# A change to a kernel

A Trainium2 kernel in raw Bass. Each change is traced through the code before it is run; then its result is given, and at the end why.

## The inputs

The reference program's inputs, by name, type and shape:

~~~text
x: float32 [4, 1024, 512]
ctx_1024: float32 [4, 64, 512]
fside_Bx16xSxS2_0: float32 [4, 16, 1024, 64]
L0_xattn_wq: float32 [512, 1024]
L0_xattn_bq: float32 [1024]
L0_xattn_wk: float32 [512, 1024]
L0_xattn_bk: float32 [1024]
L0_xattn_wv: float32 [512, 1024]
L0_xattn_bv: float32 [1024]
L0_xattn_wo: float32 [1024, 512]
L0_xattn_bo: float32 [512]
L0_xattn_ln_g: float32 [512]
L0_xattn_ln_b: float32 [512]
L1_xattn_ln1_g: float32 [512]
L1_xattn_ln1_b: float32 [512]
L1_xattn_ln2_g: float32 [512]
L1_xattn_ln2_b: float32 [512]
L1_xattn_ln3_g: float32 [512]
L1_xattn_ln3_b: float32 [512]
L1_xattn_a1_wq: float32 [512, 512]
L1_xattn_a1_wk: float32 [512, 512]
L1_xattn_a1_wv: float32 [512, 512]
L1_xattn_a1_wo: float32 [512, 512]
L1_xattn_a1_bo: float32 [512]
L1_xattn_a2_wq: float32 [512, 512]
L1_xattn_a2_wk: float32 [512, 512]
L1_xattn_a2_wv: float32 [512, 512]
L1_xattn_a2_wo: float32 [512, 512]
L1_xattn_a2_bo: float32 [512]
L1_xattn_ff_w1: float32 [512, 4096]
L1_xattn_ff_b1: float32 [4096]
L1_xattn_ff_w2: float32 [2048, 512]
L1_xattn_ff_b2: float32 [512]
L1_xattn_d_q1: float32 [1]
L1_xattn_d_k1: float32 [1]
L1_xattn_d_v1: float32 [1]
L1_xattn_d_w1: float32 [1]
L1_xattn_d_q2: float32 [1]
L1_xattn_d_k2: float32 [1]
L1_xattn_d_v2: float32 [1]
L1_xattn_d_w2: float32 [1]
~~~

## The kernel

This version passes the check below. Parts that the changes do not touch are left out, as marked.

~~~python
from contextlib import ExitStack
import concourse.bass as bass
from concourse import mybir
F32 = mybir.dt.float32
F32R = mybir.dt.float32r
BF16 = mybir.dt.bfloat16
FP16 = mybir.dt.float16
ALU = mybir.AluOpType
ACT = mybir.ActivationFunctionType
AX = mybir.AxisListType.X
P = 128
B, S, D = 4, 1024, 512
SC = 64
H = 16
DK0, DH = 64, 32
CH = 512
NC = S // CH
NT = CH // P
KT = D // P
PAIRS = H // 2
HG = H // 4
FF = 2048
FT = FF // P
KEYT = S // P
UNITS = HG * NT * 4
ROUND = 12582912.0
HALF = 1024.0
EPS0, EPS1 = 1e-6, 1e-5
Q_LOW, Q_HIGH = -128.0, 127.0
W_HIGH = 255.0
RAW, SPLIT = 2, 2
def weight_blocks():
    def whole(name, row, col):
        return (name, row, col, col + 256)
    blocks = [whole("k0", 0, 0), whole("k0", 0, 512), whole("v0", 0, 0), whole("v0", 0, 512),
              whole("k2", 0, 0), whole("v2", 0, 0)]
    for _ in range(NC):
        blocks += [whole("q0", 0, 0), whole("q0", 0, 512), whole("o0", 0, 0), whole("o0", 512, 0),
                   whole("q1", 0, 0), whole("k1", 0, 0), whole("v1", 0, 0)]
    for _ in range(NC):
        blocks += [whole("o1", 0, 0), whole("q2", 0, 0), whole("o2", 0, 0)]
        up = [("f1", 0, 256 * i, FF + 256 * i) for i in range(FF // 256)]
        down = [whole("f2", 512 * j, 0) for j in range(FF // 512)]
        blocks += up[0:4] + down[0:1] + up[4:6] + down[1:2] + up[6:8] + down[2:4]
    return blocks
BLOCKS = weight_blocks()
NBLK = len(BLOCKS)
A_BLK = 7
C_BLK = (NBLK - 6 - NC * A_BLK) // NC
FIRST_A = [6 + A_BLK * c for c in range(NC)]
LO_BY_DVE = (1, 2, 3, 4, 5, 6)
HI_BY_ACT = LO_BY_DVE + tuple(n + 4 for n in FIRST_A)
HI_NORM_DVE = (0, 1)
DOWN = (7, 10, 13, 14)
FIRST_C = [6 + NC * A_BLK + C_BLK * c for c in range(NC)]
def before(blocks, n):
    return n - sum(1 for i in blocks if i < n)
def bank_fills():
    fills = [("ctxT", 0), ("k0", 0, 1), ("k0", 1, 2), ("v0", 0, 3), ("k0T", 7), ("v0", 1, 4), ("k2", 5), ("v2", 6), ("k2T", 0)]
    for c in range(NC):
        fills += [("xT", c, k, k) for k in range(KT)]
        for m in range(PAIRS):
            fills += [("q0", c, m, m % 2), ("s0", c, m, 2 + m % 2), ("p0T", c, m, 4 + m % 2), ("c0", c, m, 6 + m % 2)]
        fills += [("o0", c, t, t) for t in range(NT)]
        fills += [("h1T", c, k, 4 + k) for k in range(KT)]
        fills += [("q1", c, m, m) for m in range(KT)]
        fills += [("k1", c, m, 4 + m) for m in range(KT)]
        fills += [("v1", c, t, t) for t in range(NT)]
    for c in range(NC):
        fills += [("s1", c, u, 2 * (u % 3)) for u in range(UNITS)]
        fills += [("p1T", c, u, 4 if u >= UNITS - 7 and u % 2 else 6) for u in range(UNITS)]
        fills += [("a1", c, g, 7) for g in range(HG)]
        fills += [("o1", c, t, t) for t in range(NT)]
        fills += [("h2T", c, k, 4 + k) for k in range(KT)]
        fills += [("q2", c, m, m) for m in range(KT)]
        for t in range(NT):
            fills += [("s2", c, t, 4 + 2 * (t % 2)), ("p2T", c, t, t % 2), ("a2", c, t, 2 + t % 2)]
        fills += [("o2", c, t, t) for t in range(NT)]
        fills += [("h3T", c, k, 4 + k) for k in range(KT)]
        for i in range(FT):
            fills += [("g", c, i, 4 + 2 * (i % 2)), ("a", c, i, 5 + 2 * (i % 2))]
        fills += [("f2", c, t, t) for t in range(NT)]
    place, count = {}, [0] * 8
    for *key, bank in fills:
        place[tuple(key)] = (bank, count[bank])
        count[bank] += 1
    return place, count
FILL, FILLS = bank_fills()
def tmp_order():
    order = []
    for c in range(NC):
        order += [("q0", c, m) for m in range(PAIRS)] + [("h1T", c, k) for k in range(KT)]
    for c in range(NC):
        for kind in ("a1", "h2T", "a2", "h3T"):
            order += [(kind, c, k) for k in range(4)]
    return {key: n for n, key in enumerate(order)}
TMP = tmp_order()
def norm_order():
    order = []
    for c in range(NC):
        for t in range(NT):
            order += [(2 * c, t), (2 * c + 1, t)]
    order += [(j, t) for j in range(2 * NC, 4 * NC) for t in range(NT)]
    return {key: n for n, key in enumerate(order)}
NORM = norm_order()
# ... lines 106 to 118 left out
BLOCK_END, PARTIALS = block_ends()
ORDER = {key: n for n, key in enumerate(FILL)}
EARLY = 2
N_CONST = 7 + 9 + 8
class Signal:
    def __init__(self, sem, per_batch, credit=0):
        self.sem, self.per_batch, self.credit = sem, per_batch, credit
    def at(self, b, k):
        assert k + self.credit >= 1
        return b * self.per_batch + (k + self.credit)
def build(nc, a, out):
    ctx = ExitStack()
    with ctx:
        def sb(name, shape, dt=F32):
            return ctx.enter_context(nc.sbuf_tensor(name, shape, dt))
        def sem(name):
            return ctx.enter_context(nc.semaphore(name))
        def signal(name, per_batch, credit=0):
            return Signal(sem(name), per_batch, credit)
        w_raw = [sb(f"w_raw{i}", [P, 4, 512]) for i in range(RAW)]
        w_hi = [sb(f"w_hi{i}", [P, 4, 512], F32R) for i in range(SPLIT)]
        w_lo = [sb(f"w_lo{i}", [P, 4, 512], F32R) for i in range(SPLIT)]
        x = sb("x", [P, NC * NT, D])
        q1 = sb("q1", [P, HG, S], BF16)
        k1 = sb("k1", [P, HG, S], BF16)
        v1 = sb("v1", [P, KEYT, D], BF16)
        ht_hi = sb("ht_hi", [P, KT, CH], F32R)
        ht_lo = sb("ht_lo", [P, KT, CH], F32R)
# ... lines 147 to 176 left out
        rr = [sb(f"row_scale{i}", [P, H]) for i in range(NT)]
        mx1 = sb("mx1", [P, 4])
        nb1 = sb("nb1", [P, 4])
        sum1 = sb("sum1", [P, 8])
        den1 = sb("den1", [P, 8])
        rec1 = sb("rec1", [P, 8])
        def scope(items):
            with ExitStack() as s:
                return [s.enter_context(nc.sbuf_tensor(n, sh, dt)) for n, sh, dt in items]
        _, z = scope([("pad_c0", [P, 2 * PAIRS, CH], F32), ("z", [P, NT, D], F32)])
        c0_hi, c0_lo, q0h0, q0h1, q0l0, q0l1, p0h0, p0h1, p0l0, p0l1, e00, e01, e02, e03, f0, f1 = scope(
            [("c0_hi", [P, PAIRS, CH], F32R), ("c0_lo", [P, PAIRS, CH], F32R)]
            + [(f"q0_{n}", [P, CH], F32R) for n in ("hi0", "hi1", "lo0", "lo1")]
            + [(f"p0_{n}", [P, CH], F32R) for n in ("hi0", "hi1", "lo0", "lo1")]
            + [(f"e0_{i}", [P, NT, 2, SC], F32) for i in range(4)]
# ... lines 192 to 194 left out
        NE, NH = 8, 4
# ... lines 196 to 206 left out
        (_, _, qt0, qt1) = scope([("pad_z", [P, NT, D], F32), ("pad_q2", [P, 12 * 1024 // 4], F32),
                                  ("qt0", [P, CH], F32), ("qt1", [P, CH], F32)])
        kv_tmp, qt = [kv_tmp0, kv_tmp1, kv_tmp2], [qt0, qt1]
        psum = ctx.enter_context(nc.psum_tensor("psum", [P, 8, 512], F32))
        waits_over = sem("waits_over")
        consts_loaded, consts_ready, ident_ready = sem("consts_loaded"), sem("consts_ready"), sem("ident_ready")
        raw_loaded = [signal(f"raw_loaded{i}", 32 * NBLK // RAW) for i in range(RAW)]
        w_split = signal("w_split", NBLK - len(LO_BY_DVE), 2)
        w_split_dve = signal("w_split_dve", len(LO_BY_DVE))
        w_hi_act = signal("w_hi_act", len(HI_BY_ACT))
        partial = signal("partial", PARTIALS, 1)
        w_hi_done = signal("w_hi_done", NBLK - len(HI_BY_ACT))
        ctx_loaded = signal("ctx_loaded", 16)
        x_loaded = [signal(f"x_loaded{c}", 16) for c in range(NC)]
        out_stored = [signal(f"out_stored{c}", 16, 16) for c in range(NC)]
        f_loaded = [signal(f"f_loaded{i}", 32 * NC * PAIRS // 2) for i in range(2)]
        filled = [signal(f"filled{i}", FILLS[i], 1) for i in range(8)]
        emptied = [signal(f"emptied{i}", FILLS[i], 1) for i in range(8)]
# ... lines 225 to 236 left out
        z_ready = signal("z_ready", NC * 3 * NT)
# ... lines 238 to 250 left out
        def bank(i):
            return psum[:, i, :]
        def wait_filled(eng, b, key):
            i, n = FILL[key]
            eng.wait_ge(filled[i].sem, filled[i].at(b, n + 1))
        def wait_emptied(eng, b, key):
            i, n = FILL[key]
            eng.wait_ge(emptied[i].sem, emptied[i].at(b, n + 1))
        def wait_block_split(eng, b, n):
            if n in LO_BY_DVE:
                eng.wait_ge(w_split_dve.sem, w_split_dve.at(b, LO_BY_DVE.index(n) + 1))
            else:
                eng.wait_ge(w_split.sem, w_split.at(b, before(LO_BY_DVE, n + 1)))
        def wait_block_used(eng, b, n):
            kind, *rest = BLOCK_END[n]
            back = 0 if n >= 0 else 1
            if kind == "partial":
                eng.wait_ge(partial.sem, partial.at(b, rest[0] + 1 - back * PARTIALS))
            else:
                i, m = FILL[BLOCK_END[n]]
                eng.wait_ge(filled[i].sem, filled[i].at(b, m + 1 - back * FILLS[i]))
        def wait_split(eng, b, key):
            eng.wait_ge(tmp_used.sem, tmp_used.at(b, TMP[key] + 1))
        def halves(row, c1, c2, w):
            src = a[w][row:row + 512]
            return [src[:, c1:c1 + 256].rearrange("(k p) n -> p k n", p=P),
                    src[:, c2:c2 + 256].rearrange("(k p) n -> p k n", p=P)]
        W_NAMES = {"q0": "L0_xattn_wq", "k0": "L0_xattn_wk", "v0": "L0_xattn_wv", "o0": "L0_xattn_wo",
                   "q1": "L1_xattn_a1_wq", "k1": "L1_xattn_a1_wk", "v1": "L1_xattn_a1_wv", "o1": "L1_xattn_a1_wo",
                   "q2": "L1_xattn_a2_wq", "k2": "L1_xattn_a2_wk", "v2": "L1_xattn_a2_wv", "o2": "L1_xattn_a2_wo",
                   "f1": "L1_xattn_ff_w1", "f2": "L1_xattn_ff_w2"}
        block = ctx.enter_context(nc.Block())
        @block.sync
        def _(sp):
            with sp.Fori(0, B) as b:
                def load_block(n):
                    wait_block_split(sp, b, n - RAW)
                    name, row, c1, c2 = BLOCKS[n]
                    for i, src in enumerate(halves(row, c1, c2, W_NAMES[name])):
                        sp.dma_start(w_raw[n % RAW][:, :, 256 * i:256 * i + 256], src).then_inc(raw_loaded[n % RAW].sem, 16)
                def load_bias(c, m):
                    n = c * PAIRS + m
                    if n >= 2:
                        wait_emptied(sp, b, ("s0", (n - 2) // PAIRS, (n - 2) % PAIRS))
                    for h in range(2):
                        src = a["fside"][bass.ds(b, 1), 2 * m + h, c * CH:(c + 1) * CH, :]
                        sp.dma_start(fbias[n % 2][:, :, h, :], src.rearrange("o (t p) s -> p (o t) s", p=P)
                                     ).then_inc(f_loaded[n % 2].sem, 16)
                def load_x(c):
                    sp.wait_ge(out_stored[c].sem, out_stored[c].at(b, 0))
                    sp.dma_start(x[:, c * NT:(c + 1) * NT, :],
                                 a["x"][bass.ds(b, 1), c * CH:(c + 1) * CH, :].rearrange("o (t p) d -> p (o t) d", p=P)
                                 ).then_inc(x_loaded[c].sem, 16)
                load_block(0)
                load_block(1)
                wait_block_used(sp, b, -2)
                sp.dma_start(ctx_sb[:], a["ctx"][bass.ds(b, 1)].rearrange("o s d -> (o s) d")).then_inc(ctx_loaded.sem, 16)
                load_x(0)
                for n in range(2, 6):
                    load_block(n)
                for c in range(NC):
                    n = FIRST_A[c]
                    load_block(n)
                    load_block(n + 1)
                    if c + 1 < NC:
                        load_x(c + 1)
                    for m in (0, 1, 2):
                        load_bias(c, m)
                    load_block(n + 2)
                    for m in (3, 4):
                        load_bias(c, m)
                    load_block(n + 3)
                    for m in (5, 6, 7):
                        load_bias(c, m)
                    for i in (4, 5, 6):
                        load_block(n + i)
                for n in range(FIRST_C[0], NBLK):
                    load_block(n)
            for c in range(NC):
                sp.wait_ge(out_stored[c].sem, 16 + 16 * B)
        @block.gpsimd
        def _(pool):
            pool.memset(ident[:], 0.0).then_inc(ident_ready, 1)
            pool.memset(mhalf[:], -0.5).then_inc(ident_ready, 1)
            pool.wait_ge(ident_ready, 2)
            pool.affine_select(out=ident[:], in_=ident[:], compare_op=ALU.not_equal, fill=1.0, base=0,
                               pattern=[[-1, P]], channel_multiplier=1).then_inc(ident_ready, 1)
            pool.sem_inc(w_split.sem, w_split.credit)
            with pool.Fori(0, B) as b:
                def split_hi(n):
                    pool.wait_ge(raw_loaded[n % RAW].sem, raw_loaded[n % RAW].at(b, 32 * (n // RAW + 1)))
                    wait_block_used(pool, b, n - SPLIT)
                    pool.sem_inc(waits_over, 1)
                    pool.tensor_scalar(w_hi[n % SPLIT][:], w_raw[n % RAW][:], 1.0, 0.0, ALU.mult, ALU.add
                                       ).then_inc(w_hi_done.sem, 1)
                def split_lo(n, k=slice(0, 4)):
                    if n in HI_BY_ACT:
                        pool.wait_ge(w_hi_act.sem, w_hi_act.at(b, HI_BY_ACT.index(n) + 1))
                        pool.sem_inc(waits_over, 1)
                    else:
                        pool.wait_ge(w_hi_done.sem, w_hi_done.at(b, before(HI_BY_ACT, n + 1)))
                    ins = pool.tensor_tensor(w_lo[n % SPLIT][:, k], w_raw[n % RAW][:, k], w_hi[n % SPLIT][:, k].bitcast(F32),
                                             ALU.subtract)
                    if k.stop == 4:
                        ins.then_inc(w_split.sem, 1)
                def split(n):
                    split_hi(n)
                    split_lo(n)
                def rsqrt(j, t):
                    pool.wait_ge(var_ready.sem, var_ready.at(b, NORM[j, t] + 1))
                    pool.tensor_tensor(rstd[:, t:t + 1], ve[:, t:t + 1], mhalf[:, t:t + 1], ALU.pow).then_inc(rstd_ready.sem, 1)
                def add_bias(c, bias):
                    xc = x[:, c * NT:(c + 1) * NT, :]
                    row = rows[bias][:].rearrange("p (o d) -> p o d", o=1).broadcast_to((P, NT, D))
                    pool.tensor_tensor(xc, xc, row, ALU.add).then_inc(bias_added.sem, 1)
                def wait_normalised(n):
                    pool.wait_ge(z_ready.sem, z_ready.at(b, n * NT))
                def scale_unit(c, u):
                    n = c * UNITS + u
                    pool.wait_ge(rec_ready.sem, rec_ready.at(b, n // 4 + 1))
                    if u >= NH:
                        wait_filled(pool, b, ("p1T", c, u - NH))
                    pool.sem_inc(waits_over, 1)
                    pool.tensor_scalar(w1[u % NH][:], e1[u % NE][:], rec1[:, u % 8:u % 8 + 1], HALF,
                                       ALU.mult, ALU.add).then_inc(w1_ready.sem, 1)
                split(0)
                for c in range(NC):
# ... lines 378 to 383 left out
                    for m in range(PAIRS):
                        n = c * PAIRS + m
                        pool.wait_ge(sum0_ready.sem, sum0_ready.at(b, n + 1))
                        pool.sem_inc(waits_over, 1)
                        e = e0[m % 4][:].rearrange("p t h s -> p (t h) s")
                        r = rr[m % 2][:, 0:2 * NT].rearrange("p (g o) -> p g o", o=1).broadcast_to((P, 2 * NT, SC))
                        pool.tensor_tensor(e, e, r, ALU.mult).then_inc(p0_ready.sem, 1)
                        if m in (2, 6):
                            split_hi(n0 + 2 + m // 4)
# ... lines 393 to 402 left out
                for c in range(NC):
# ... lines 404 to 417 left out
                    for t in range(NT):
                        pool.wait_ge(sum2_ready.sem, sum2_ready.at(b, c * NT + t + 1))
                        pool.sem_inc(waits_over, 1)
                        e = e2[t][:]
                        r = rr[t][:].rearrange("p (h o) -> p h o", o=1).broadcast_to((P, H, SC))
                        pool.tensor_tensor(e, e, r, ALU.mult).then_inc(scaled2.sem, 1)
                        pool.wait_ge(scaled2.sem, scaled2.at(b, c * NT + t + 1))
                        if t >= 2:
                            wait_filled(pool, b, ("p2T", c, t - 2))
                        pool.sem_inc(waits_over, 1)
                        pool.tensor_scalar(w2[t % 2][:], e.rearrange("p h s -> p (h s)"), 1.0, HALF, ALU.mult, ALU.add
                                           ).then_inc(w2_ready.sem, 1)
# ... lines 430 to 439 left out
        def _(act):
# ... lines 441 to 448 left out
                act.dma_start(delta[:, i:i + 1], a[n].partition_broadcast(P)).then_inc(consts_loaded, 16)
                n_const += 1
            assert n_const == N_CONST
            act.wait_ge(consts_ready, 1)
            act.sem_inc(out_stored[0].sem, 16)
            act.sem_inc(out_stored[1].sem, 16)
            with act.Fori(0, B) as b:
                def to_tmp(key, hi, view=lambda v: v, **kw):
                    n = TMP[key]
                    wait_filled(act, b, key)
                    act.wait_ge(tmp_used.sem, tmp_used.at(b, n + 1 - 2))
                    i = FILL[key][0]
                    if hi is not None:
                        act.activation(hi, view(bank(i)), ACT.Identity, **kw)
                    act.activation(tmp[n % 2][:], bank(i), ACT.Identity, **kw).then_inc(emptied[i].sem, 1)
                def norm_T(kind, c, g, bb):
                    for k in range(KT):
                        key = (kind, c, k)
                        to_tmp(key, None if k in HI_NORM_DVE else ht_hi[:, k, :], scale=cols[g][:, k:k + 1], bias=cols[bb][:, k:k + 1])
                def block_hi(n):
                    act.wait_ge(raw_loaded[n % RAW].sem, raw_loaded[n % RAW].at(b, 32 * (n // RAW + 1)))
                    wait_block_used(act, b, n - SPLIT)
                    act.activation(w_hi[n % SPLIT][:], w_raw[n % RAW][:], ACT.Copy).then_inc(w_hi_act.sem, 1)
                def to_rows(key, dst):
                    wait_filled(act, b, key)
                    i = FILL[key][0]
                    act.activation(dst, bank(i)[0:SC, :], ACT.Copy).then_inc(emptied[i].sem, 1)
                wait_filled(act, b, ("ctxT",))
                src = bank(0)[:, 0:KT * SC].rearrange("p (k s) -> p k s", s=SC)
                act.activation(ht_hi[:, :, 0:SC], src, ACT.Copy)
                act.activation(ht_hi[:, :, SC:2 * SC], src, ACT.Copy).then_inc(xhi_done.sem, 1)
                block_hi(1)
                block_hi(2)
# ... lines 482 to 488 left out
                for c in range(NC):
                    for k in range(KT):
                        wait_filled(act, b, ("xT", c, k))
                        act.activation(ht_hi[:, k, :], bank(k), ACT.Copy).then_inc(xhi_done.sem, 1)
                    for s in range(PAIRS + 5):
                        if s < PAIRS:
# ... lines 495 to 501 left out
                        if 0 <= m < PAIRS:
                            wait_filled(act, b, ("p0T", c, m))
                            act.activation(p0_hi[m % 2][:], bank(4 + m % 2), ACT.Copy).then_inc(phi_done.sem, 1)
                        m = s - 5
                        if 0 <= m < PAIRS:
                            wait_filled(act, b, ("c0", c, m))
                            act.activation(c0_hi[:, m, :], bank(6 + m % 2), ACT.Copy).then_inc(chi_done.sem, 1)
                    block_hi(FIRST_A[c] + 4)
                    norm_T("h1T", c, "L1_xattn_ln1_g", "L1_xattn_ln1_b")
                for c in range(NC):
# ... lines 512 to 541 left out
                        wait_filled(act, b, ("g", c, i))
                        g = FILL["g", c, i][0]
                        act.activation(gate[i % 2][:], bank(g), ACT.Gelu, bias=cols["L1_xattn_ff_b1"][:, FT + i:FT + i + 1]
                                       ).then_inc(emptied[g].sem, 1)
                    for t in range(NT):
                        wait_emptied(act, b, ("f2", c, t))
                    act.dma_start(out[bass.ds(b, 1), c * CH:(c + 1) * CH, :].rearrange("o (t p) d -> p (o t) d", p=P),
                                  x[:, c * NT:(c + 1) * NT, :]).then_inc(out_stored[c].sem, 16)
        @block.vector
        def _(dve):
            steps = [0]
            def link(ins):
                steps[0] += 1
                ins.then_inc(step, 1)
                return ins
            def landed():
                dve.wait_ge(step, steps[0])
            def restart():
                landed()
                dve.sem_clear(step)
                steps[0] = 0
# ... lines 563 to 574 left out
            dve.wait_ge(ident_ready, 3)
            dve.tensor_copy(ident16[:], ident[:])
            dve.tensor_scalar(nscale[:], scale[:], -1.0, None, ALU.mult).then_inc(consts_ready, 1)
            for s in [tmp_used] + emptied:
                dve.sem_inc(s.sem, s.credit)
            restart()
            with dve.Fori(0, B) as b:
                count = {"qt": 0}
                def emptied_bank(ins, key):
                    return ins.then_inc(emptied[FILL[key][0]].sem, 1)
                def lo_part(lo, v, hi):
                    return dve.tensor_tensor(lo, v, hi.bitcast(F32), ALU.subtract)
                def take_rest(key, hi, lo, view=lambda v: v):
                    wait_emptied(dve, b, key)
                    lo_part(lo, view(tmp[TMP[key] % 2][:]), hi).then_inc(tmp_used.sem, 1)
                def block_lo(n):
                    dve.wait_ge(w_hi_act.sem, w_hi_act.at(b, HI_BY_ACT.index(n) + 1))
                    lo_part(w_lo[n % SPLIT][:], w_raw[n % RAW][:], w_hi[n % SPLIT][:]).then_inc(w_split_dve.sem, 1)
                def quantise(key, width, inv_delta, write):
                    i = FILL[key][0]
                    wait_filled(dve, b, key)
                    t = qt[count["qt"] % 2][:, 0:width]
                    count["qt"] += 1
                    emptied_bank(dve.tensor_scalar(t, bank(i)[:, 0:width], inv_delta, ROUND, ALU.mult, ALU.add), key)
                    wait_emptied(dve, b, key)
                    link(dve.tensor_scalar(t, t, ROUND + Q_LOW, ROUND + Q_HIGH, ALU.max, ALU.min))
                    landed()
                    return write(t)
                def unround(dst, v):
                    return dve.tensor_scalar(dst, v, -ROUND, None, ALU.add)
# ... lines 605 to 640 left out
                def write_k2(t):
                    t = t.rearrange("p (m s) -> p m s", s=SC)
                    for h in range(4):
                        p = slice(32 * h, 32 * h + 32)
                        ins = unround(k2[p, :, SC * h:SC * h + SC], t[p])
                    return ins
                def write_v2(t):
                    t = t.rearrange("p (m h d) -> p m h d", h=2, d=DH)
                    for i, (p, _) in enumerate(parts):
                        ins = unround(v2[p, :, DH * i:DH * i + DH], t[p, :, i, :])
                    return ins
                quantise(("v2",), D, inv[:, 6:7], write_v2).then_inc(kv_ready.sem, 1)
                quantise(("k2T",), HG * SC, inv[:, 5:6], write_k2).then_inc(kv_ready.sem, 1)
                def residual(kind, c, t):
                    key = (kind, c, t)
                    xt = x[:, c * NT + t, :]
                    wait_filled(dve, b, key)
                    return dve.tensor_tensor(xt, bank(FILL[key][0]), xt, ALU.add)
                def variance(c, t, eps):
                    link(dve.bn_stats(stats[:, t, :], x[:, c * NT + t, :]))
                    landed()
                    link(dve.bn_aggr(mv[:, t, :], stats[:, t, :]))
                    landed()
                    dve.tensor_scalar(ve[:, t:t + 1], mv[:, t, 1:2], eps, None, ALU.add).then_inc(var_ready.sem, 1)
                def wait_rstd(j, t):
                    dve.wait_ge(rstd_ready.sem, rstd_ready.at(b, NORM[j, t] + 1))
                def wait_bias(j):
                    dve.wait_ge(bias_added.sem, bias_added.at(b, j + 1))
                def residual_variance(kind, c, t, eps):
                    emptied_bank(residual(kind, c, t), (kind, c, t))
                    wait_emptied(dve, b, (kind, c, t))
                    variance(c, t, eps)
                def normalise(c, j, t):
                    wait_rstd(j, t)
                    dve.tensor_scalar(z[:, t, :], x[:, c * NT + t, :], mv[:, t, 0:1], rstd[:, t:t + 1],
                                      ALU.subtract, ALU.mult).then_inc(z_ready.sem, 1)
                def residual_norm(kind, c, j, steps=range(NT + 1)):
                    for s in steps:
                        if s < NT:
                            residual_variance(kind, c, s, EPS1)
                        if s >= 1:
                            normalise(c, j, s - 1)
                def split_norm_T(kind, c):
                    for k in range(KT):
                        if k in HI_NORM_DVE:
                            wait_emptied(dve, b, (kind, c, k))
                            link(dve.tensor_copy(ht_hi[:, k, :], tmp[TMP[kind, c, k] % 2][:]))
                            landed()
                        take_rest((kind, c, k), ht_hi[:, k, :], ht_lo[:, k, :])
                for c in range(NC):
# ... lines 691 to 747 left out
                    for m in range(HG):
                        quantise(("q1", c, m), CH, inv[:, 0:1], lambda t: unround(q1[:, m, here], t)).then_inc(qkv1_ready.sem, 1)
                    for m in range(HG):
                        quantise(("k1", c, m), CH, inv[:, 1:2], lambda t: unround(k1[:, m, here], t)).then_inc(qkv1_ready.sem, 1)
                    for t in range(NT):
                        quantise(("v1", c, t), D, inv[:, 2:3], lambda v: unround(v1[:, c * NT + t, :], v)).then_inc(qkv1_ready.sem, 1)
                for c in range(NC):
                    for s in range(UNITS + 15):
# ... lines 756 to 768 left out
                        if 0 <= u < UNITS:
                            wait_filled(dve, b, ("s1", c, u))
                            i = FILL["s1", c, u][0]
                            dve.tensor_reduce(mx1[:, u % 4:u % 4 + 1], psum[:, i:i + 2, :].rearrange("p i n -> p (i n)"),
                                              AX, ALU.max).then_inc(maxed1.sem, 1)
                        g = (s - 6) // 4
                        if s >= 6 and (s - 6) % 4 == 0 and g < UNITS // 4:
# ... lines 776 to 786 left out
                    for m in range(HG):
                        quantise(("q2", c, m), CH, inv[:, 4:5], lambda t: unround(q2T[:, m, :], t)).then_inc(q2_ready.sem, 1)
                    for s in range(NT + 3):
                        if s < NT:
# ... lines 791 to 822 left out
                    for i in range(FT):
# ... lines 824 to 830 left out
                        if i % 4 == 0 and j >= 2:
                            wait_block_used(dve, b, FIRST_C[c] + DOWN[j - 2])
                        hi, lo = u_hi[j % 2][:, i % 4, :], u_lo[j % 2][:, i % 4, :]
                        link(dve.tensor_copy(hi, prod[i % 2][:]))
                        landed()
                        lo_part(lo, prod[i % 2][:], hi).then_inc(u_ready.sem, 1)
                    wait_bias(NC + 3 * c + 2)
                    for t in range(NT):
                        emptied_bank(residual("f2", c, t), ("f2", c, t))
                restart()
        @block.tensor
        def _(pe):
            pe.wait_ge(ident_ready, 3)
            pe.wait_ge(consts_ready, 1)
            for s in [partial] + filled:
                pe.sem_inc(s.sem, s.credit)
            with pe.Fori(0, B) as b:
                def wait_empty(key):
                    i, n = FILL[key]
                    pe.wait_ge(emptied[i].sem, emptied[i].at(b, n))
                def wait_bank(i, key):
                    n = sum(1 for k in FILL if FILL[k][0] == i and ORDER[k] < ORDER[key])
                    pe.wait_ge(emptied[i].sem, emptied[i].at(b, n))
                def done(ins, key):
                    return ins.then_inc(filled[FILL[key][0]].sem, 1)
                def wait_block(n):
                    wait_block_split(pe, b, n)
                def part(ins):
                    return ins.then_inc(partial.sem, 1)
                def three(o, s_hi, s_lo, m_hi, m_lo, first, last):
                    pe.matmul(o, s_hi, m_hi, start=first, stop=False)
                    pe.matmul(o, s_hi, m_lo, start=False, stop=False)
                    return pe.matmul(o, s_lo, m_hi, start=False, stop=last)
                def w_cols(n, k, cs):
                    return w_hi[n % SPLIT][:, k, cs], w_lo[n % SPLIT][:, k, cs]
                def feature_major(o, n, cs, width=CH, wait=lambda k: None):
                    for k in range(KT):
                        wait(k)
                        ins = three(o, *w_cols(n, k, cs), ht_hi[:, k, 0:width], ht_lo[:, k, 0:width], k == 0, k == KT - 1)
                    return ins
                def token_major(o, n, t, hi, lo, k0=0, first=True, last=True, wait=lambda k: None, ks=range(4)):
                    q = slice(t * P, t * P + P)
                    for k in ks:
                        wait(k)
                        ins = three(o, hi[:, k0 + k, q], lo[:, k0 + k, q], *w_cols(n, k, slice(0, 512)),
                                    first and k == 0, last and k == 3)
                    return ins
                count = {"z": 0}
                def transposes(kind, c, t, row):
                    for k in range(KT):
                        key = (kind, c, k)
                        if t == 0:
                            wait_empty(key)
                        ins = pe.transpose(bank(FILL[key][0])[:, t * P:t * P + P], row[:, k * P:k * P + P], ident[:])
                        if t == NT - 1:
                            done(ins, key)
                def norm_T(kind, c, t):
                    count["z"] += 1
                    pe.wait_ge(z_ready.sem, z_ready.at(b, count["z"]))
                    transposes(kind, c, t, z[:, t, :])
                def when_split(kind, c, first):
                    return (lambda k: wait_split(pe, b, (kind, c, k))) if first else (lambda k: None)
                pe.wait_ge(ctx_loaded.sem, ctx_loaded.at(b, 16))
                wait_empty(("ctxT",))
                pe.sem_inc(waits_over, 1)
                for k in range(KT):
                    ins = pe.transpose(bank(0)[:, k * SC:k * SC + SC], ctx_sb[:, k * P:k * P + P], ident[0:SC, 0:SC])
                done(ins, ("ctxT",))
                wait_emptied(pe, b, ("ctxT",))
                def context_product(n, key):
                    wait_block(n)
                    wait_empty(key)
                    done(token_major(bank(FILL[key][0]), n, 0, ht_hi, ht_lo), key)
                def transpose_keys(key, rows_of, n_tiles):
                    wait_empty(key)
                    pe.sem_inc(waits_over, 1)
                    for m in range(n_tiles):
                        ins = pe.transpose(bank(FILL[key][0])[:, m * SC:m * SC + SC], rows_of(m), ident[0:SC, 0:SC])
                    done(ins, key)
# ... lines 910 to 919 left out
                for c in range(NC):
# ... lines 921 to 926 left out
                    for s in range(PAIRS + 5):
                        if s < PAIRS:
# ... lines 929 to 931 left out
                            wait_empty(key)
                            split = (lambda k: wait_emptied(pe, b, ("xT", c, k))) if s == 0 else (lambda k: None)
                            done(feature_major(bank(s % 2), n0 + s // 4, slice(s % 4 * P, s % 4 * P + P), wait=split), key)
                        m = s - 1
# ... lines 936 to 968 left out
                    for s in range(NT + 2):
                        if s < NT:
# ... lines 971 to 973 left out
                            for half in range(s < EARLY, 2):
                                split = (lambda k: wait_emptied(pe, b, ("c0", c, 4 * half + k))) if s == 0 else (lambda k: None)
                                if s == 0:
                                    wait_block(n0 + 2 + half)
# ... lines 978 to 981 left out
                    for i, kind in enumerate(("q1", "k1")):
                        wait_block(n0 + 4 + i)
                        for m in range(HG):
                            key = (kind, c, m)
                            wait_empty(key)
                            done(feature_major(bank(FILL[key][0]), n0 + 4 + i, slice(m * P, m * P + P),
                                               wait=when_split("h1T", c, i == 0 and m == 0)), key)
                    wait_block(n0 + 6)
                    for t in range(NT):
# ... lines 991 to 993 left out
                for c in range(NC):
# ... lines 995 to 997 left out
                    for s in range(UNITS + 13):
# ... lines 999 to 1032 left out
                        if s >= UNITS + 4 and (s - UNITS) % 3 == 1 and (s - UNITS - 4) // 3 < EARLY:
                            t = (s - UNITS - 4) // 3
                            if t == 0:
                                wait_emptied(pe, b, ("s1", c, UNITS - 1))
                                wait_block(FIRST_C[c])
                                wait_split(pe, b, ("a1", c, KT - 2))
                            wait_empty(("o1", c, t))
# ... lines 1040 to 1096 left out
                    def up(n, i8):
                        wait_block(n)
                        for i2 in range(2):
                            i = 2 * i8 + i2
                            for kind, at in (("g", 256), ("a", 0)):
                                key = (kind, c, i)
                                wait_empty(key)
                                done(feature_major(bank(FILL[key][0]), n, slice(at + i2 * P, at + i2 * P + P),
                                               wait=when_split("h3T", c, i == 0 and kind == "g")), key)
                    def down(n, j):
                        wait_block(n)
                        pe.wait_ge(u_ready.sem, u_ready.at(b, c * FT + 4 * j + 4))
                        for t in range(NT):
                            if j == 0:
                                wait_empty(("f2", c, t))
                            ins = token_major(bank(t), n, t, u_hi[j % 2], u_lo[j % 2], 0, j == 0, j == 3)
                            if j == 3:
                                done(ins, ("f2", c, t))
                        if j < 3:
                            part(ins)
# ... lines 1117 to 1121 left out
NAMES = ["x", "ctx_1024", "fside_Bx16xSxS2_0", "L0_xattn_wq", "L0_xattn_bq", "L0_xattn_wk", "L0_xattn_bk", "L0_xattn_wv",
# ... lines 1123 to 1128 left out
SHORT = {"ctx_1024": "ctx", "fside_Bx16xSxS2_0": "fside"}
def kernel(**inputs):
# ... lines 1131 to 1135 left out
    for name in NAMES:
        v = np.ascontiguousarray(inputs[name])
        arrays[f"in_{name}"] = v
        aps[SHORT.get(name, name)] = nc.dram_tensor(f"in_{name}", v.shape, mybir.dt.from_np(v.dtype), kind="ExternalInput").ap()
    out = nc.dram_tensor("out", (B, S, D), F32, kind="ExternalOutput").ap()
# ... lines 1141 to 1143 left out
~~~

## The check

Each version is built for the chip and then run in the instruction-level simulator with its race detector on. The run must end, and the outputs must be finite and agree with the reference within bounds. A version can fail by a data race, a semaphore race, a deadlock, NaN or inf, wrong values, a read of memory that it has not written, or a refusal by the build. The simulator fills memory that was never written with NaN and refuses most reads of bytes that still belong to an earlier tile. The race detector takes semaphore waits and drains, with what follows from them, as order. Queue order serves between TensorE's matmuls and transposes, except in the row-tile case below; on another engine it does not order a compute instruction's write after an earlier compute instruction's read, whatever the distance. It also counts as data races, when nothing orders them, two engines on one PSUM bank and 32-partition quadrant, reads included; two matmuls from different row tiles of one tiling mode into one bank and quadrant; and two Pool instructions in which different Q7 cores both read or both write the same 16 partitions, the cores being counted from each operand's start partition. A wait on an engine's compute instruction covers its earlier compute instructions. Most reads of SBUF or PSUM bytes last written under another tensor's name are refused, padding included.

## Change 1, to the kernel above

~~~diff
--- before.py
+++ after.py
@@ -28,7 +28,7 @@
 EPS0, EPS1 = 1e-6, 1e-5
 Q_LOW, Q_HIGH = -128.0, 127.0
 W_HIGH = 255.0
-RAW, SPLIT = 2, 2
+RAW, SPLIT = 2, 3
 def weight_blocks():
     def whole(name, row, col):
         return (name, row, col, col + 256)
@@ -49,10 +49,22 @@
 C_BLK = (NBLK - 6 - NC * A_BLK) // NC
 FIRST_A = [6 + A_BLK * c for c in range(NC)]
 LO_BY_DVE = (1, 2, 3, 4, 5, 6)
-HI_BY_ACT = LO_BY_DVE + tuple(n + 4 for n in FIRST_A)
+HI_BY_ACT = LO_BY_DVE + (FIRST_A[0] + 4,)
 HI_NORM_DVE = (0, 1)
 DOWN = (7, 10, 13, 14)
 FIRST_C = [6 + NC * A_BLK + C_BLK * c for c in range(NC)]
+FIRSTS = list(range(0, FIRST_A[0] + A_BLK)) + list(range(FIRST_C[0], FIRST_C[1]))
+KEPT = {BLOCKS[n]: r for r, n in enumerate(FIRSTS)}
+assert len(KEPT) == len(FIRSTS) and all(k in KEPT for k in BLOCKS)
+THREE = FIRST_C[1]
+def is_raw(b, n):
+    return b == 0 and n in FIRSTS
+def slot_of(g):
+    return g % 2 if g < THREE else (2, 1, 0)[(g - THREE) % 3]
+def slot_before(g):
+    return max((p for p in range(max(0, g - 4), g) if slot_of(p) == slot_of(g)), default=None)
+def loads_into(g):
+    return sum(1 for p in range(g + 1) if slot_of(p) == slot_of(g) and not is_raw(*divmod(p, NBLK)))
 def before(blocks, n):
     return n - sum(1 for i in blocks if i < n)
 def bank_fills():
@@ -135,9 +147,14 @@
             return ctx.enter_context(nc.semaphore(name))
         def signal(name, per_batch, credit=0):
             return Signal(sem(name), per_batch, credit)
-        w_raw = [sb(f"w_raw{i}", [P, 4, 512]) for i in range(RAW)]
-        w_hi = [sb(f"w_hi{i}", [P, 4, 512], F32R) for i in range(SPLIT)]
-        w_lo = [sb(f"w_lo{i}", [P, 4, 512], F32R) for i in range(SPLIT)]
+        def scope(items):
+            with ExitStack() as s:
+                return [s.enter_context(nc.sbuf_tensor(n, sh, dt)) for n, sh, dt in items]
+        kept = nc.dram_tensor("kept", (len(FIRSTS), 2, P, 2048), F32R, kind="Internal").ap()
+        w_raw = scope([(f"w_raw{i}", [P, 4, 512], F32) for i in range(RAW)])
+        w_two = [sb("w_hi2", [P, 4, 512], F32R), sb("w_lo2", [P, 4, 512], F32R)]
+        w_hi = [sb(f"w_hi{i}", [P, 4, 512], F32R) for i in range(2)] + w_two[0:1]
+        w_lo = [sb(f"w_lo{i}", [P, 4, 512], F32R) for i in range(2)] + w_two[1:2]
         x = sb("x", [P, NC * NT, D])
         q1 = sb("q1", [P, HG, S], BF16)
         k1 = sb("k1", [P, HG, S], BF16)
@@ -180,9 +197,6 @@
         sum1 = sb("sum1", [P, 8])
         den1 = sb("den1", [P, 8])
         rec1 = sb("rec1", [P, 8])
-        def scope(items):
-            with ExitStack() as s:
-                return [s.enter_context(nc.sbuf_tensor(n, sh, dt)) for n, sh, dt in items]
         _, z = scope([("pad_c0", [P, 2 * PAIRS, CH], F32), ("z", [P, NT, D], F32)])
         c0_hi, c0_lo, q0h0, q0h1, q0l0, q0l1, p0h0, p0h1, p0l0, p0l1, e00, e01, e02, e03, f0, f1 = scope(
             [("c0_hi", [P, PAIRS, CH], F32R), ("c0_lo", [P, PAIRS, CH], F32R)]
@@ -210,12 +224,14 @@
         psum = ctx.enter_context(nc.psum_tensor("psum", [P, 8, 512], F32))
         waits_over = sem("waits_over")
         consts_loaded, consts_ready, ident_ready = sem("consts_loaded"), sem("consts_ready"), sem("ident_ready")
-        raw_loaded = [signal(f"raw_loaded{i}", 32 * NBLK // RAW) for i in range(RAW)]
-        w_split = signal("w_split", NBLK - len(LO_BY_DVE), 2)
-        w_split_dve = signal("w_split_dve", len(LO_BY_DVE))
-        w_hi_act = signal("w_hi_act", len(HI_BY_ACT))
+        raw_loaded = [signal(f"raw_loaded{i}", 0) for i in range(RAW)]
+        w_kept = sem("w_kept")
+        w_loaded = [sem(f"w_loaded{i}") for i in range(SPLIT)]
+        w_split = signal("w_split", 0)
+        w_split_dve = signal("w_split_dve", 0)
+        w_hi_act = signal("w_hi_act", 0)
         partial = signal("partial", PARTIALS, 1)
-        w_hi_done = signal("w_hi_done", NBLK - len(HI_BY_ACT))
+        w_hi_done = signal("w_hi_done", 0)
         ctx_loaded = signal("ctx_loaded", 16)
         x_loaded = [signal(f"x_loaded{c}", 16) for c in range(NC)]
         out_stored = [signal(f"out_stored{c}", 16, 16) for c in range(NC)]
@@ -257,10 +273,12 @@
             i, n = FILL[key]
             eng.wait_ge(emptied[i].sem, emptied[i].at(b, n + 1))
         def wait_block_split(eng, b, n):
-            if n in LO_BY_DVE:
-                eng.wait_ge(w_split_dve.sem, w_split_dve.at(b, LO_BY_DVE.index(n) + 1))
+            if not is_raw(b, n):
+                eng.wait_ge(w_loaded[slot_of(b * NBLK + n)], 32 * loads_into(b * NBLK + n))
+            elif n in LO_BY_DVE:
+                eng.wait_ge(w_split_dve.sem, w_split_dve.at(0, LO_BY_DVE.index(n) + 1))
             else:
-                eng.wait_ge(w_split.sem, w_split.at(b, before(LO_BY_DVE, n + 1)))
+                eng.wait_ge(w_split.sem, w_split.at(0, before(LO_BY_DVE, FIRSTS.index(n) + 1)))
         def wait_block_used(eng, b, n):
             kind, *rest = BLOCK_END[n]
             back = 0 if n >= 0 else 1
@@ -269,6 +287,14 @@
             else:
                 i, m = FILL[BLOCK_END[n]]
                 eng.wait_ge(filled[i].sem, filled[i].at(b, m + 1 - back * FILLS[i]))
+        def wait_slot_free(eng, b, n):
+            g = slot_before(b * NBLK + n)
+            if g is not None:
+                if is_raw(*divmod(g, NBLK)):
+                    eng.wait_ge(w_kept, 32 * (FIRSTS.index(g) + 1))
+                wait_block_used(eng, *divmod(g, NBLK))
+        def w_of(b, n):
+            return slot_of(b * NBLK + n)
         def wait_split(eng, b, key):
             eng.wait_ge(tmp_used.sem, tmp_used.at(b, TMP[key] + 1))
         def halves(row, c1, c2, w):
@@ -282,29 +308,46 @@
         block = ctx.enter_context(nc.Block())
         @block.sync
         def _(sp):
-            with sp.Fori(0, B) as b:
+            for b in range(B):
+                def keep_block(r):
+                    n = FIRSTS[r]
+                    wait_block_split(sp, 0, n)
+                    for i, part in enumerate((w_hi, w_lo)):
+                        sp.dma_start(kept[r, i], part[w_of(0, n)][:].rearrange("p k n -> p (k n)")).then_inc(w_kept, 16)
                 def load_block(n):
-                    wait_block_split(sp, b, n - RAW)
-                    name, row, c1, c2 = BLOCKS[n]
-                    for i, src in enumerate(halves(row, c1, c2, W_NAMES[name])):
-                        sp.dma_start(w_raw[n % RAW][:, :, 256 * i:256 * i + 256], src).then_inc(raw_loaded[n % RAW].sem, 16)
+                    if is_raw(b, n):
+                        r = FIRSTS.index(n)
+                        if r >= RAW:
+                            keep_block(r - RAW)
+                        name, row, c1, c2 = BLOCKS[n]
+                        for i, src in enumerate(halves(row, c1, c2, W_NAMES[name])):
+                            sp.dma_start(w_raw[r % RAW][:, :, 256 * i:256 * i + 256], src).then_inc(raw_loaded[r % RAW].sem, 16)
+                        return
+                    if b == 0 and n == THREE:
+                        for r in range(len(FIRSTS) - RAW, len(FIRSTS)):
+                            keep_block(r)
+                    r = KEPT[BLOCKS[n]]
+                    sp.wait_ge(w_kept, 32 * (r + 1))
+                    wait_slot_free(sp, b, n)
+                    for i, part in enumerate((w_hi, w_lo)):
+                        sp.dma_start(part[w_of(b, n)][:].rearrange("p k n -> p (k n)"), kept[r, i]).then_inc(w_loaded[w_of(b, n)], 16)
                 def load_bias(c, m):
                     n = c * PAIRS + m
                     if n >= 2:
                         wait_emptied(sp, b, ("s0", (n - 2) // PAIRS, (n - 2) % PAIRS))
                     for h in range(2):
-                        src = a["fside"][bass.ds(b, 1), 2 * m + h, c * CH:(c + 1) * CH, :]
+                        src = a["fside"][b:b + 1, 2 * m + h, c * CH:(c + 1) * CH, :]
                         sp.dma_start(fbias[n % 2][:, :, h, :], src.rearrange("o (t p) s -> p (o t) s", p=P)
                                      ).then_inc(f_loaded[n % 2].sem, 16)
                 def load_x(c):
                     sp.wait_ge(out_stored[c].sem, out_stored[c].at(b, 0))
                     sp.dma_start(x[:, c * NT:(c + 1) * NT, :],
-                                 a["x"][bass.ds(b, 1), c * CH:(c + 1) * CH, :].rearrange("o (t p) d -> p (o t) d", p=P)
+                                 a["x"][b:b + 1, c * CH:(c + 1) * CH, :].rearrange("o (t p) d -> p (o t) d", p=P)
                                  ).then_inc(x_loaded[c].sem, 16)
                 load_block(0)
                 load_block(1)
                 wait_block_used(sp, b, -2)
-                sp.dma_start(ctx_sb[:], a["ctx"][bass.ds(b, 1)].rearrange("o s d -> (o s) d")).then_inc(ctx_loaded.sem, 16)
+                sp.dma_start(ctx_sb[:], a["ctx"][b:b + 1].rearrange("o s d -> (o s) d")).then_inc(ctx_loaded.sem, 16)
                 load_x(0)
                 for n in range(2, 6):
                     load_block(n)
@@ -335,21 +378,26 @@
             pool.wait_ge(ident_ready, 2)
             pool.affine_select(out=ident[:], in_=ident[:], compare_op=ALU.not_equal, fill=1.0, base=0,
                                pattern=[[-1, P]], channel_multiplier=1).then_inc(ident_ready, 1)
-            pool.sem_inc(w_split.sem, w_split.credit)
-            with pool.Fori(0, B) as b:
+            for b in range(B):
                 def split_hi(n):
-                    pool.wait_ge(raw_loaded[n % RAW].sem, raw_loaded[n % RAW].at(b, 32 * (n // RAW + 1)))
-                    wait_block_used(pool, b, n - SPLIT)
+                    if not is_raw(b, n):
+                        return
+                    r = FIRSTS.index(n)
+                    pool.wait_ge(raw_loaded[r % RAW].sem, 32 * (r // RAW + 1))
+                    wait_slot_free(pool, b, n)
                     pool.sem_inc(waits_over, 1)
-                    pool.tensor_scalar(w_hi[n % SPLIT][:], w_raw[n % RAW][:], 1.0, 0.0, ALU.mult, ALU.add
+                    pool.tensor_scalar(w_hi[w_of(b, n)][:], w_raw[r % RAW][:], 1.0, 0.0, ALU.mult, ALU.add
                                        ).then_inc(w_hi_done.sem, 1)
                 def split_lo(n, k=slice(0, 4)):
+                    if not is_raw(b, n):
+                        return
+                    r = FIRSTS.index(n)
                     if n in HI_BY_ACT:
-                        pool.wait_ge(w_hi_act.sem, w_hi_act.at(b, HI_BY_ACT.index(n) + 1))
+                        pool.wait_ge(w_hi_act.sem, w_hi_act.at(0, HI_BY_ACT.index(n) + 1))
                         pool.sem_inc(waits_over, 1)
                     else:
-                        pool.wait_ge(w_hi_done.sem, w_hi_done.at(b, before(HI_BY_ACT, n + 1)))
-                    ins = pool.tensor_tensor(w_lo[n % SPLIT][:, k], w_raw[n % RAW][:, k], w_hi[n % SPLIT][:, k].bitcast(F32),
+                        pool.wait_ge(w_hi_done.sem, w_hi_done.at(0, before(HI_BY_ACT, FIRSTS.index(n) + 1)))
+                    ins = pool.tensor_tensor(w_lo[w_of(b, n)][:, k], w_raw[r % RAW][:, k], w_hi[w_of(b, n)][:, k].bitcast(F32),
                                              ALU.subtract)
                     if k.stop == 4:
                         ins.then_inc(w_split.sem, 1)
@@ -452,7 +500,7 @@
             act.wait_ge(consts_ready, 1)
             act.sem_inc(out_stored[0].sem, 16)
             act.sem_inc(out_stored[1].sem, 16)
-            with act.Fori(0, B) as b:
+            for b in range(B):
                 def to_tmp(key, hi, view=lambda v: v, **kw):
                     n = TMP[key]
                     wait_filled(act, b, key)
@@ -466,9 +514,12 @@
                         key = (kind, c, k)
                         to_tmp(key, None if k in HI_NORM_DVE else ht_hi[:, k, :], scale=cols[g][:, k:k + 1], bias=cols[bb][:, k:k + 1])
                 def block_hi(n):
-                    act.wait_ge(raw_loaded[n % RAW].sem, raw_loaded[n % RAW].at(b, 32 * (n // RAW + 1)))
-                    wait_block_used(act, b, n - SPLIT)
-                    act.activation(w_hi[n % SPLIT][:], w_raw[n % RAW][:], ACT.Copy).then_inc(w_hi_act.sem, 1)
+                    if not is_raw(b, n):
+                        return
+                    r = FIRSTS.index(n)
+                    act.wait_ge(raw_loaded[r % RAW].sem, 32 * (r // RAW + 1))
+                    wait_slot_free(act, b, n)
+                    act.activation(w_hi[w_of(b, n)][:], w_raw[r % RAW][:], ACT.Copy).then_inc(w_hi_act.sem, 1)
                 def to_rows(key, dst):
                     wait_filled(act, b, key)
                     i = FILL[key][0]
@@ -545,7 +596,7 @@
                                        ).then_inc(emptied[g].sem, 1)
                     for t in range(NT):
                         wait_emptied(act, b, ("f2", c, t))
-                    act.dma_start(out[bass.ds(b, 1), c * CH:(c + 1) * CH, :].rearrange("o (t p) d -> p (o t) d", p=P),
+                    act.dma_start(out[b:b + 1, c * CH:(c + 1) * CH, :].rearrange("o (t p) d -> p (o t) d", p=P),
                                   x[:, c * NT:(c + 1) * NT, :]).then_inc(out_stored[c].sem, 16)
         @block.vector
         def _(dve):
@@ -578,7 +629,7 @@
             for s in [tmp_used] + emptied:
                 dve.sem_inc(s.sem, s.credit)
             restart()
-            with dve.Fori(0, B) as b:
+            for b in range(B):
                 count = {"qt": 0}
                 def emptied_bank(ins, key):
                     return ins.then_inc(emptied[FILL[key][0]].sem, 1)
@@ -588,8 +639,11 @@
                     wait_emptied(dve, b, key)
                     lo_part(lo, view(tmp[TMP[key] % 2][:]), hi).then_inc(tmp_used.sem, 1)
                 def block_lo(n):
-                    dve.wait_ge(w_hi_act.sem, w_hi_act.at(b, HI_BY_ACT.index(n) + 1))
-                    lo_part(w_lo[n % SPLIT][:], w_raw[n % RAW][:], w_hi[n % SPLIT][:]).then_inc(w_split_dve.sem, 1)
+                    if not is_raw(b, n):
+                        return
+                    r, i = FIRSTS.index(n), w_of(b, n)
+                    dve.wait_ge(w_hi_act.sem, w_hi_act.at(0, HI_BY_ACT.index(n) + 1))
+                    lo_part(w_lo[i][:], w_raw[r % RAW][:], w_hi[i][:]).then_inc(w_split_dve.sem, 1)
                 def quantise(key, width, inv_delta, write):
                     i = FILL[key][0]
                     wait_filled(dve, b, key)
@@ -840,11 +894,12 @@
                 restart()
         @block.tensor
         def _(pe):
+            count = {"z": 0}
             pe.wait_ge(ident_ready, 3)
             pe.wait_ge(consts_ready, 1)
             for s in [partial] + filled:
                 pe.sem_inc(s.sem, s.credit)
-            with pe.Fori(0, B) as b:
+            for b in range(B):
                 def wait_empty(key):
                     i, n = FILL[key]
                     pe.wait_ge(emptied[i].sem, emptied[i].at(b, n))
@@ -862,7 +917,7 @@
                     pe.matmul(o, s_hi, m_lo, start=False, stop=False)
                     return pe.matmul(o, s_lo, m_hi, start=False, stop=last)
                 def w_cols(n, k, cs):
-                    return w_hi[n % SPLIT][:, k, cs], w_lo[n % SPLIT][:, k, cs]
+                    return w_hi[w_of(b, n)][:, k, cs], w_lo[w_of(b, n)][:, k, cs]
                 def feature_major(o, n, cs, width=CH, wait=lambda k: None):
                     for k in range(KT):
                         wait(k)
@@ -875,7 +930,6 @@
                         ins = three(o, hi[:, k0 + k, q], lo[:, k0 + k, q], *w_cols(n, k, slice(0, 512)),
                                     first and k == 0, last and k == 3)
                     return ins
-                count = {"z": 0}
                 def transposes(kind, c, t, row):
                     for k in range(KT):
                         key = (kind, c, k)
@@ -886,7 +940,7 @@
                             done(ins, key)
                 def norm_T(kind, c, t):
                     count["z"] += 1
-                    pe.wait_ge(z_ready.sem, z_ready.at(b, count["z"]))
+                    pe.wait_ge(z_ready.sem, count["z"])
                     transposes(kind, c, t, z[:, t, :])
                 def when_split(kind, c, first):
                     return (lambda k: wait_split(pe, b, (kind, c, k))) if first else (lambda k: None)
~~~

### Trace

1. The diff, hunk by hunk.
 - `SPLIT` goes 2→3. `HI_BY_ACT` loses block `FIRST_A[1] + 4` = 17.
 - New tables and helpers: `FIRSTS`, `KEPT`, `THREE`, `is_raw`, `slot_of`, `slot_before`, `loads_into`.
 - `kept`, a DRAM tensor, is added. `w_raw` moves into a scope, so `w_hi2`/`w_lo2` take its bytes. The `scope` helper moves up.
 - New semaphores are `w_kept` and `w_loaded[3]`. `w_split` loses its credit, and the split semaphores count batch 0 only.
 - `wait_block_split` is rewritten. `wait_slot_free` and `w_of` are new.
 - SP: a Python loop, `keep_block`, and a new `load_block`.
 - Pool, ACT and DVE: splitting happens only if `is_raw`. All engines use static loops.
 - PE: slot indices come from `w_of`, and the `z` count runs across batches.

2. Block numbers. The prefix has 6 blocks, each A part 7 and each C part 3 + 8 + 4 = 15. NBLK = 6 + 14 + 30 = 50, `C_BLK` = 15, `FIRST_A` = [6, 13] and `FIRST_C` = [20, 35]. `FIRSTS` is 0..12 and 20..34, 28 entries. Their keys are distinct, and blocks 13..19 and 35..49 repeat them, so both asserts hold. `THREE` = 35.

3. Overlay. `w_raw0`, `w_raw1`, `w_hi2` and `w_lo2` are each 4·512·4 = 8192 bytes per partition. Slot 2 therefore lies on both raw buffers, and its first load is g = 35. Is raw data still being read then? `load_block(35)` first keeps r = 26 and 27. Each keep waits for its block's split, and those splits are the last raw readers. The overlap of bytes is closed by that wait. The persistent weight space does not grow.

4. Slots. For g < 35 the slot is g % 2. Blocks 35, 36, 37, 38 take slots 2, 1, 0, 2. `slot_before(35)` finds no slot 2 in 31..34 and returns None. `slot_before(36)` = 33 and `slot_before(37)` = 34. Later slots repeat every three blocks, within the search window of four. The mapping is consistent.

5. `raw_loaded`. Block r adds 32 to semaphore r % 2, and its waiter asks for 32·(r // 2 + 1). Blocks 0 and 1 give 32 each, and block 12 gives 32·7 = 224 on semaphore 0. Block 20 is r = 13 and uses raw buffer 1. This closes.

6. First trips of SP. `load_block(0)` and `load_block(1)` load without a keep. `load_block(2)` first runs `keep_block(0)`, which waits for w_split ≥ 1 and starts two DMAs of +16, reaching `w_kept` = 32. For block 2, ACT's `wait_slot_free` finds g = 0 and waits for w_kept ≥ 32·(0 + 1) = 32. The keep is queued without needing block 2's split, so this step advances.

7. Middle trips. Raw block r leads to `keep_block(r - 2)` in the same call, and block r's split needs exactly keep r − 2. At block 12, `keep_block(10)` is issued. Keeps 0..10 now stand queued, so the highest value `w_kept` can reach is 11·32 = 352.

8. Does the hand-over from raw to kept blocks work at 13? SP's c = 1 trip calls `load_block(13)`. `is_raw(0, 13)` is false, because 13 is not in `FIRSTS`, so no keep is issued on this path. The test `b == 0 and n == THREE` fails as 13 ≠ 35.
 - `r = KEPT[BLOCKS[13]]` is the first q0 block, r = 6. The wait is for 32·7 = 224, which is satisfied.
 - `wait_slot_free(sp, 0, 13)`: `slot_before(13)` searches 9..12 for slot 1 and gets 11. `is_raw(0, 11)` is true and `FIRSTS.index(11)` = 11, so the wait is for `w_kept` ≥ 32·12 = 384.

9. Who can bring `w_kept` from 352 to 384? Only `keep_block`, on SP, increments it. `keep_block(11)` comes from `r - RAW` with r = 13, which is block 20. That call sits in `for n in range(FIRST_C[0], NBLK)`, behind `load_block(13)` on the same instruction stream. No credit is given to `w_kept`. SP waits for an increment that only its own later instruction would start, so it never leaves block 13 of batch 0. The SP body is printed in full, so no omitted line stands between.

10. What follows on the other engines? PE's use of block 13 waits for w_loaded[1] ≥ 32·loads_into(13) = 32, and that first load is never issued. The queries of layer 0 for c = 1 cannot start, and output c = 1 is never stored. SP's final `out_stored` waits are not reached either. Other engines cannot free SP, whatever the DMA timing.

11. Does `w_kept` have a second fault? Keep 0 and keep 1 can be in flight together, since block 1's split does not depend on keep 0. Block 2's wait for 32 is then on a semaphore that keep 1 also raises. The Trainium skill's page on DMA says that completion is not FIFO per issuing engine and that two DMAs in flight sharing one semaphore can satisfy a wait for the earlier one early. Keep 1's 32 could stand in for part of keep 0's. That is a possible semaphore race, and it lies earlier in time than block 13. Whether it is reported depends on how the detector treats increments from one issuing queue.

12. Remaining places.
 - `w_split` without credit: block 0 waits for 1, and block 7 (six DVE blocks before it) waits for 2, matching Pool's increments.
 - `w_hi_done`: block 0 gives 1 and block 7 gives 2. Block 10 is ACT's, and its index 6 asks for 7.
 - `z_ready`: the running count equals the old b·24 + count, because each batch has NC·3·NT = 24.
 - `kept[r, i]` has shape [128, 2048], the same as a flattened weight part, and both are F32R, so no cast is asked of an SP DMA.
 - `wait_block_used(…, -2)` on SP is unchanged in form.

13. Weighing. The stall at block 13 is certain on every schedule: it needs 384 and at most 352 can arrive. The shared `w_kept` count is a possible semaphore race met sooner, and it is the main rival. The certain fault ranks first, so the forecast is that SP hangs in batch 0 and the run cannot end.

Verdict before the run: it deadlocks (chance of passing: 2 in 100).

### Result

The version was refused by the build.

~~~text
ValueError: only gpsimd can initiate dmas that cast (dtypes that differ, or float32r to float32r), but attempted to cast in_=AP(tensor=SBTensorHandle(name='w_hi0', shape=VecI64([128, 4, 512]), dtype=dt.float32r, base_partition=0, manual_sbuf_range=None, manual_base_name=None, donated_from=None), offset=0, ap=[[2048, 128], [1, 2048]], const_val=None, runtime_checks=(), dep_tracking_offset=None) to out=AP(tensor=DRamTensorHandle(name='kept', shape=VecI64([28, 2, 128, 2048]), dtype=dt.float32r, base_partition=0, manual_sbuf_range=None, manual_base_name=None, donated_from=None), offset=0, ap=[[2048, 128], [1, 2048]], const_val=None, runtime_checks=(), dep_tracking_offset=None)
  line 309, in build: @block.sync
  line 353, in _: load_block(n)
  line 321, in load_block: keep_block(r - RAW)
  line 316, in keep_block: sp.dma_start(kept[r, i], part[w_of(0, n)][:].rearrange("p k n -> p (k n)")).then_inc(w_kept, 16)
~~~

## Trying a fix

The message names SP's first store in `keep_block`: `in_` is `w_hi0` and `out` is `kept`, both float32r, and such a copy counts as a cast that only gpsimd may start. Step 12 read the equal dtypes as no cast, which is wrong. The change set this off by declaring `kept` as `F32R` and copying `w_hi`/`w_lo` unviewed; the load back in `load_block` has the same slip. The copies need equal non-cast dtypes with the same bits, so `kept` becomes `F32` and both SBUF sides are viewed as `F32`; moving them to Pool would put SP's waits in Pool's stream. Two faults behind it are mended too. Steps 8 and 9 hold: keeps 11 and 12 must precede block 13, and blocks 20 and 21 must not repeat them. Step 11's shared count needs one semaphore per parity of r.

~~~diff
--- before.py
+++ after.py
@@ -151,5 +151,5 @@
             with ExitStack() as s:
                 return [s.enter_context(nc.sbuf_tensor(n, sh, dt)) for n, sh, dt in items]
-        kept = nc.dram_tensor("kept", (len(FIRSTS), 2, P, 2048), F32R, kind="Internal").ap()
+        kept = nc.dram_tensor("kept", (len(FIRSTS), 2, P, 2048), F32, kind="Internal").ap()
         w_raw = scope([(f"w_raw{i}", [P, 4, 512], F32) for i in range(RAW)])
         w_two = [sb("w_hi2", [P, 4, 512], F32R), sb("w_lo2", [P, 4, 512], F32R)]
@@ -226,5 +226,5 @@
         consts_loaded, consts_ready, ident_ready = sem("consts_loaded"), sem("consts_ready"), sem("ident_ready")
         raw_loaded = [signal(f"raw_loaded{i}", 0) for i in range(RAW)]
-        w_kept = sem("w_kept")
+        w_kept = [sem(f"w_kept{i}") for i in range(RAW)]
         w_loaded = [sem(f"w_loaded{i}") for i in range(SPLIT)]
         w_split = signal("w_split", 0)
@@ -292,5 +292,6 @@
             if g is not None:
                 if is_raw(*divmod(g, NBLK)):
-                    eng.wait_ge(w_kept, 32 * (FIRSTS.index(g) + 1))
+                    r = FIRSTS.index(g)
+                    eng.wait_ge(w_kept[r % RAW], 32 * (r // RAW + 1))
                 wait_block_used(eng, *divmod(g, NBLK))
         def w_of(b, n):
@@ -314,9 +315,10 @@
                     wait_block_split(sp, 0, n)
                     for i, part in enumerate((w_hi, w_lo)):
-                        sp.dma_start(kept[r, i], part[w_of(0, n)][:].rearrange("p k n -> p (k n)")).then_inc(w_kept, 16)
+                        sp.dma_start(kept[r, i], part[w_of(0, n)][:].bitcast(F32).rearrange("p k n -> p (k n)")
+                                     ).then_inc(w_kept[r % RAW], 16)
                 def load_block(n):
                     if is_raw(b, n):
                         r = FIRSTS.index(n)
-                        if r >= RAW:
+                        if r >= RAW and FIRSTS[r - RAW] == n - RAW:
                             keep_block(r - RAW)
                         name, row, c1, c2 = BLOCKS[n]
@@ -324,12 +326,14 @@
                             sp.dma_start(w_raw[r % RAW][:, :, 256 * i:256 * i + 256], src).then_inc(raw_loaded[r % RAW].sem, 16)
                         return
-                    if b == 0 and n == THREE:
-                        for r in range(len(FIRSTS) - RAW, len(FIRSTS)):
+                    if b == 0 and n in (FIRST_A[1], THREE):
+                        end = sum(1 for i in FIRSTS if i < n)
+                        for r in range(end - RAW, end):
                             keep_block(r)
                     r = KEPT[BLOCKS[n]]
-                    sp.wait_ge(w_kept, 32 * (r + 1))
+                    sp.wait_ge(w_kept[r % RAW], 32 * (r // RAW + 1))
                     wait_slot_free(sp, b, n)
                     for i, part in enumerate((w_hi, w_lo)):
-                        sp.dma_start(part[w_of(b, n)][:].rearrange("p k n -> p (k n)"), kept[r, i]).then_inc(w_loaded[w_of(b, n)], 16)
+                        sp.dma_start(part[w_of(b, n)][:].bitcast(F32).rearrange("p k n -> p (k n)"), kept[r, i]
+                                     ).then_inc(w_loaded[w_of(b, n)], 16)
                 def load_bias(c, m):
                     n = c * PAIRS + m
~~~

Both copies become float32 to float32, so SP may start them and the bits stay. Block 13 finds keeps 11 and 12 issued, block 35 finds 26 and 27, and each of the 28 keeps occurs once. A keep follows a wait for the previous keep of its parity, which closes the count race. The main risk is a build rule that float32r matmul operands come from a float32r writer. Waits in left-out lines are a smaller one. Chance of passing: 62 in 100.

The patched version passed the check.

The pass confirms that both copies build on SP as float32, and that the whole schedule runs with no deadlock or race reported; it was not run on a chip. The patch cures the fault for the check. The two other mends were not tested singly. "keeps 11 and 12 must precede block 13" is too strong: `slot_before(13)` is 11 and `slot_before(14)` is 12, so `keep_block(12)` could follow `load_block(13)`.

## Why change 1 failed

The deciding rule is the builder's own, and the Trainium skill's DMA page states it too: a float32r source is read as float32, so a float32r destination always casts, and casts belong to the gpsimd queue. Before the change SP loaded only float32 tiles such as `w_raw`; `w_hi` and `w_lo` were written by compute engines and met no DMA.

Two further rules decide what stood behind the refusal. A wait on a stream cannot be met by an increment that only a later instruction of that stream starts. And a DMA's increment that a wait for other DMAs' increments did not count is safe only when it is ordered after the wait, or after the increments that the wait counted; two keeps in flight on one semaphore have neither order.

On a chip. The build refuses this version, so no program exists and nothing reaches a chip.

The trace in hindsight. Step 12 went wrong. It said that `kept[r, i]` and the weight part are "both F32R, so no cast is asked of an SP DMA". Equal dtypes were taken to mean no cast, without testing float32r itself. The declaration of `kept`, the `F32R` tiles and the queue `sp.dma_start` were all printed.

The stall of steps 8 to 10 recounts correctly, but was never run, since the build came first. The patched version does not have it: `if b == 0 and n in (FIRST_A[1], THREE)` issues the missing keeps before the wait.

The shared count of step 11 was not run either. The patched version increments `w_kept[r % RAW]`, so keeps 0 and 1 no longer share a semaphore. Keep 2, on keep 0's semaphore, waits for block 2's split, and ACT starts that split's high part only after it has waited for keep 0.

To carry over. When a change adds a DMA on the SP or ACT queue to or from a float32r tile, check the destination's dtype: float32r to float32r counts as a cast that only gpsimd may issue, so a plain copy needs equal dtypes other than float32r on both sides, as float32 in the patch.
